# A change to a kernel

A Trainium2 kernel in Tile. Each change is traced through the code before it is run; then its result is given, and at the end why.

## The inputs

The reference program's inputs, by name, type and shape:

~~~text
x: float32 [8, 256, 256]
ctx_2048: float32 [8, 77, 512]
mask_BxS2_ik0: int32 [8, 77]
g_xattn: float32 [2]
g_ffn: float32 [2]
L0_xattn_b: float32 [1]
L0_ffn_gate_w: float32 [64, 256]
L0_ffn_gate_bias: float32 [64]
L0_ffn_Wg: float32 [64, 176, 256]
L0_ffn_Wu: float32 [64, 176, 256]
L0_ffn_Wd: float32 [64, 256, 176]
L0_ffn_Sg: float32 [352, 256]
L0_ffn_Su: float32 [352, 256]
L0_ffn_Sd: float32 [256, 352]
L1_xattn_w_qkv: float32 [768, 256]
L1_xattn_w_proj: float32 [256, 256]
L1_xattn_b_proj: float32 [256]
L1_ffn_norm_w: float32 [256]
L1_ffn_w1: float32 [1024, 256]
L1_ffn_w3: float32 [1024, 256]
L1_ffn_w2: float32 [256, 1024]
L1_ffn_gate_w: float32 [8, 256]
L1_ffn_a1: float32 [8, 16, 256]
L1_ffn_b1: float32 [8, 1024, 16]
L1_ffn_a3: float32 [8, 16, 256]
L1_ffn_b3: float32 [8, 1024, 16]
L1_ffn_a2: float32 [8, 16, 1024]
L1_ffn_b2: float32 [8, 256, 16]
~~~

## The kernel

This version passes the check below. Parts that the changes do not touch are left out, as marked.

~~~python
import numpy as np
from contextlib import ExitStack
import concourse.bass as bass
import concourse.tile as tile
from concourse import mybir
from concourse.masks import make_identity
from concourse._compat import with_exitstack
F32 = mybir.dt.float32
F32R = mybir.dt.float32r
BF = mybir.dt.bfloat16
F16 = mybir.dt.float16
I32 = mybir.dt.int32
# ... lines 13 to 15 left out
PSUM = bass.MemoryType.PSUM
P = 128
B, S, D = 8, 256, 256
T = B * S
NT = T // P
KC = 77
KP = 78
# ... lines 23 to 28 stand in the diff
EW = 4 * EI + 2 * D
RH, RL = 4, 6
SC0 = 32 ** -0.5
HB, PU = 0, 11
def bc(ap, shape):
    return ap.to_broadcast(shape)
class K:
    pass
def consts(k):
# ... lines 38 to 47 left out
    k.iota = cp.tile([P, NSP + U], F16, name="iota")
    nc.gpsimd.iota(k.iota, pattern=[[1, NSP + U]], base=0, channel_multiplier=0,
                   allow_small_or_imprecise_dtypes=True)
    k.tokid = cp.tile([P, NT], F32, name="tokid")
    nc.gpsimd.iota(k.tokid, pattern=[[P, NT]], base=0, channel_multiplier=1,
                   allow_small_or_imprecise_dtypes=True)
# ... lines 54 to 60 left out
    k.tg = cp.tile([P, 4], F32, name="tg")
# ... lines 62 to 64 left out
def lnstats(k, xt, pool, n=2):
    nc = k.nc
    st = pool.tile([P, n, 6], F32, name="lnst")
# ... lines 68 to 73 left out
    nc.vector.tensor_scalar(ve, mv[:, :, 1], 1e-5, None, ALU.add)
# ... lines 75 to 77 left out
def phase1(k, tc):
    nc = k.nc
    with ExitStack() as ctx:
# ... lines 81 to 86 stand in the diff
        psT = ctx.enter_context(tc.tile_pool(name="psT", bufs=1, space=PSUM))
        mski = wp.tile([1, B, KC], I32, name="mski")
        mskb = wp.tile([1, B, 4, KC], BF, name="mskb")
        gw = wp.tile([P, 2, E], F32, name="gw")
# ... lines 91 to 100 stand in the diff
        nc.scalar.dma_start(kst, k.kT)
        nc.sync.dma_start(mski, k.mask.rearrange("(o b) q -> o b q", o=1))
        nc.scalar.dma_start(vst, k.v)
        xload(1, 3)
        consts(k)
# ... lines 106 to 111 stand in the diff
                js = slice(32 * j, 32 * j + 32)
                nc.scalar.copy(kbd[b][js, :, j, :], kst[js, b])
            nc.gpsimd.memset(vaug[b][:, :, 32:33], 1.0)
            nc.gpsimd.tensor_copy(vaug[b][:, :, 0:32], vst[:, b].rearrange("q (h d) -> q h d", h=8))
        for j in range(2):
            nc.vector.tensor_scalar(mskb[:, :, j, :], mski, 1.0, 1e30, ALU.subtract, ALU.mult)
        nc.vector.tensor_copy(mskb[:, :, 2:4, :], mskb[:, :, 0:2, :])
        scq = wp.tile([P, 2, 4, E], F32, name="scq")
        gsx = wp.tile([P, 4, 16], F32, name="gsx")
# ... lines 121 to 124 left out
        st = {}
# ... lines 126 to 140 left out
        def turn(h, dst):
            tp = psT.tile([P, 2, S], F32, name="tp")
# ... lines 143 to 170 left out
        def turn_p(u):
            ee = st.pop(('ee', u))
            st['p', u] = []
            for g in range(2):
                pt = psP.tile([KC, 4, P], F32, name=f"pt{g}")
# ... lines 176 to 180 left out
        def pv(u):
            b, j = u // 2, u % 2
            p = st.pop(('p', u))
            o = psO.tile([P, 8, 33], F32, name="o")
            for hh in range(8):
                nc.tensor.matmul(o[:, hh, :], p[hh // 4][:, hh % 4, :], vaug[b][:, hh, :], start=True, stop=True)
            rc = sp.tile([P, 8], F32, name="rc")
            nc.vector.reciprocal(rc, o[:, :, 32])
            on = bp.tile([P, 8, 32], F32, name="on")
            nc.vector.scalar_tensor_tensor(on, o[:, :, 0:32], k.tg[:, 0:1], rc.unsqueeze(2).to_broadcast([P, 8, 32]), ALU.mult, ALU.mult)
# ... lines 191 to 197 stand in the diff
            lg = psT.tile([P, 2, E], F32, name="tp")
            for j in range(2):
                for c in range(2):
                    nc.tensor.matmul(lg[:, j, :], k.hT[:, c, b * S + j * P: b * S + (j + 1) * P], gw[:, c, :],
                                     start=(c == 0), stop=(c == 1))
            sl = scq[:, (b // 2) % 2, (b % 2) * 2:(b % 2) * 2 + 2, :]
            nc.scalar.activation(sl, lg, AF.Exp, scale=-1.0)
            nc.vector.tensor_scalar(sl, sl, 1.0, None, ALU.add)
            nc.vector.reciprocal(sl, sl)
        def s0(q):
# ... lines 208 to 230 left out
        def s1(q):
# ... lines 232 to 245 left out
        def s2(q):
            mk = st['mk']
            mx = bp.tile([P, 4, 8], F32, name="mx")
            rp = bp.tile([P, 4, E], F32, name="rp", bufs=1)
# ... lines 250 to 252 left out
            sel = k.sel[:, 4 * q:4 * q + 4, :]
            nc.vector.tensor_scalar(sel, rp, -2e38, None, ALU.is_lt)
            nc.vector.tensor_copy(selb[:, 4 * q:4 * q + 4, :], sel)
            rk = psT.tile([P, 4, E], F32, name="tp")
            for j in range(4):
# ... lines 258 to 260 left out
                nc.vector.tensor_tensor(cum[:, t + 1, :], cum[:, t, :], selb[:, t, :], ALU.add)
            nc.scalar.copy(k.rank[:, 4 * q:4 * q + 4, :], rk)
        def s3(q):
            ws = bp.tile([P, 4, E], F32, name="ws", bufs=1)
            nc.vector.tensor_tensor(ws, k.sel[:, 4 * q:4 * q + 4, :], scq[:, q % 2], ALU.mult)
            den = sp.tile([P, 4], F32, name="den")
            nc.vector.tensor_reduce(den, ws, AX.X, ALU.add)
# ... lines 268 to 293 stand in the diff
        for n in range(NT + 13):
            u, b = n, n // 2
            if u < NT:
                scores(u)
            if n % 2 == 0 and b + 1 < B:
                q0(b + 1)
                operands(b + 1)
            if 1 <= n <= NT:
                turn_p(n - 1)
            if 2 <= n <= NT + 1:
                pv(n - 2)
            if n % 2 == 1 and b + 1 < B:
                q1(b + 1)
# ... lines 307 to 322 stand in the diff
        nc.tensor.matmul(cnt, k.onesb, cend, start=True, stop=True)
        nbi = sp.tile([P, E], I32, name="nbi")
        nc.vector.tensor_scalar(nbi, cnt, 127.0, None, ALU.add)
# ... lines 326 to 330 left out
        nc.vector.tensor_tensor_scan(inc, k.ones64, nbf, 0.0, ALU.mult, ALU.add)
# ... lines 332 to 338 left out
        for q in range(4):
# ... lines 340 to 352 left out
            for t in range(4 * q, 4 * q + 4):
                a = op.tile([P, 8, NSP], F16, name="oa")
                nc.vector.tensor_tensor(a.rearrange("p j (c d) -> p j c d", d=2),
                                        io[:, U // 2:].unsqueeze(1).to_broadcast([P, 8, NSP // 2, 2]),
                                        hf[:, t].unsqueeze(2).to_broadcast([P, 8, NSP // 2, 2]), ALU.is_equal)
                o = op.tile([P, 8, P], F16, name="ob")
                nc.vector.tensor_tensor(o.rearrange("p j (c d) -> p j c d", d=2),
                                        io[:, 0:P // 2].unsqueeze(1).to_broadcast([P, 8, P // 2, 2]),
                                        lf[:, t].unsqueeze(2).to_broadcast([P, 8, P // 2, 2]), ALU.is_equal)
                ot = op.tile([P, 8, P], F16, name="ot")
                nc.scalar.activation(ot, o, AF.Copy, scale=k.tokid[:, t:t + 1])
# ... lines 364 to 369 stand in the diff
        nc.vector.tensor_single_scalar(k.nit, tot[:, 1:2], 2, ALU.arith_shift_right)
        nc.vector.tensor_single_scalar(tot[:, 1:2], k.nit, 2, ALU.arith_shift_left)
# ... lines 372 to 405 stand in the diff
    w = k.raw[0:EH, o + 4 * EI:o + EW].rearrange("p (c i) -> p c i", c=2)
    return (v, k.wguT[x]), (w, k.wdT[x])
def expert_parts(x, j):
    a = j * 2 * EI if j < 2 else 4 * EI + (j - 2) * D
    n = 2 * EI if j < 2 else D
    o = (x % RL) * EW
    return slice(0, P if j < 2 else EH), slice(a, a + n), slice(o + a, o + a + n)
def experts(k, tc):
    nc = k.nc
    with ExitStack() as ctx:
# ... lines 416 to 422 stand in the diff
        xh = s.tile([P, 2, P], F32R, name="xh")
        xl = s.tile([P, 2, P], F32R, name="xl")
        sg = s.tile([P, EI], F32, name="sg")
        hm = s.tile([P, EI], F32, name="hm")
# ... lines 427 to 429 left out
        tp = p.tile([P, 2, P], F32, name="tp")
        gu = [p.tile([P, 2 * EI], F32, name=f"gu{i}") for i in range(3)]
        hp = p.tile([EH, 2, P], F32, name="hp")
        yp = p.tile([P, D], F32, name="yp")
        z = s.tile([P, D], F32, name="z")
        nc.gpsimd.memset(z, 0.0)
        nc.vector.memset(hm, 0.0)
        nc.vector.memset(yp, 0.0)
        nc.gpsimd.memset(ys, 0.0)
        start = dict(pt=2, pg=3, ph=3, pd=4, as_=4, ax=3, ac=2, ah=4, ay=5, vm=4, vx=3, vh=4, gx=1, gy=3)
        S = {n: tc.alloc_semaphore("e_" + n) for n in list(start) + ["wa", "wv", "ix", "sz", "jp", "js"]}
        sgu = [tc.alloc_semaphore(f"e_gu{i}") for i in range(RL)]
        swd = [tc.alloc_semaphore(f"e_wd{i}") for i in range(RL)]
        sx = [tc.alloc_semaphore(f"e_x{i}") for i in range(U)]
        sy = [tc.alloc_semaphore(f"e_y{i}") for i in range(2)]
# ... lines 445 to 448 left out
        def counter(e, c):
            v = e.alloc_register("slot")
            e.reg_mov(v, c)
# ... lines 452 to 482 left out
        with tc.tile_critical(), nc.Block() as block:
            @block.sync
            def _(e):
# ... lines 486 to 491 left out
                with e.If(n < NIT):
                    c = e.alloc_register("zeroed")
                    e.reg_mov(c, 0)
                    with e.Fori(n, NIT, 1) as t:
                        e.reg_add(c, c, 16)
                        e.dma_start(k.yd[bass.ds(t * U * P + U * P, U * P), :].rearrange("(n p) d -> p n d", p=P),
                                    z.unsqueeze(1).to_broadcast([P, U, D])).then_inc(S["sz"], 16)
                    e.wait_ge(S["sz"], c)
                    e.sem_inc(S["js"], 1)
            @block.gpsimd
            def _(e):
# ... lines 503 to 509 stand in the diff
                    e.sem_inc(S["gx"], 1)
                def store(row, h, c):
                    e.wait_ge(S["ay"], c)
                    e.sem_inc(S["jp"], 1)
                    e.dma_start(k.yd[bass.ds(row, 2 * P), :].rearrange("(n p) d -> p n d", p=P),
                                ys[:, h * 2 * D:(h + 1) * 2 * D].rearrange("p (n d) -> p n d", n=2)).then_inc(sy[h], 16)
                def stored(h, c):
                    e.wait_ge(sy[h], c)
                    e.sem_inc(S["gy"], 2)
                e.tensor_copy(ix, k.idx[:, 0:U]).then_inc(S["ix"], 1)
# ... lines 520 to 524 left out
                with e.Fori(0, n, 1) as t:
                    c = e.snap(t * 16 + 16)
                    for u in range(U):
                        if u < U - 1:
                            ready(u + 1, c)
                        e.tensor_copy(ix[:, u:u + 1], k.idx[:, bass.ds(t * U + U + u, 1)]).then_inc(S["ix"], 1)
                        e.wait_ge(S["ix"], t * U + u + 2)
                        if u == 1:
                            stored(1, c)
                            store(t * U * P, 0, t * U + 5)
# ... lines 535 to 541 stand in the diff
                for u in range(1, U):
                    ready(u, n * 16 + 16)
                stored(1, n * 16 + 16)
                store(n * U * P, 0, n * U + 5)
                store(n * U * P + 2 * P, 1, n * U + 7)
# ... lines 547 to 549 left out
            def _(e):
                begin(e, "p")
                v, step = counter(e, 4)
                def rows():
                    for c in range(2):
                        i = e.transpose(tp[:, c, :], xs[:, c * P:(c + 1) * P], k.identf)
                    i.then_inc(S["pt"], 1)
                def hidden():
                    e.wait_ge(S["vm"], v)
                    for c in range(2):
                        i = e.transpose(hp[:, c, :], hm[:, c * EH:(c + 1) * EH], k.identf)
                    i.then_inc(S["ph"], 1)
                def down(x):
                    h = [wh[x % RH][0:EH, 4 * EI + c * D:4 * EI + (c + 1) * D] for c in range(2)]
                    l = [wl[x % RH][0:EH, 4 * EI + c * D:4 * EI + (c + 1) * D] for c in range(2)]
                    e.wait_ge(S["ah"], v)
                    for c in range(2):
                        e.matmul(yp, hh[:, c, :], h[c], start=(c == 0), stop=False)
                        e.matmul(yp, hh[:, c, :], l[c], start=False, stop=False)
                    e.wait_ge(S["vh"], v)
                    for c in range(2):
                        i = e.matmul(yp, hl[:, c, :], h[c], start=False, stop=(c == 1))
                    i.then_inc(S["pd"], 1)
                def slot(x, q):
                    h = [wh[x % RH][:, c * 2 * EI:(c + 1) * 2 * EI] for c in range(2)]
                    l = [wl[x % RH][:, c * 2 * EI:(c + 1) * 2 * EI] for c in range(2)]
                    e.wait_ge(S["ax"], v)
# ... lines 577 to 579 left out
                    e.wait_ge(S["vx"], v)
# ... lines 581 to 584 left out
                    i.then_inc(S["pg"], 1)
                    e.wait_ge(S["ay"], v)
                    e.wait_ge(S["ac"], v)
                    rows()
                    step()
                e.wait_ge(S["ac"], 3)
                rows()
                nest(e, slot, slot, down)
                hidden()
                e.wait_ge(S["ay"], v)
                step()
                down(E - 1)
            @block.scalar
            def _(e):
# ... lines 599 to 605 stand in the diff
                        return
                    if x >= RL and j % 2 == 0:
                        e.wait_ge((sgu if j == 0 else swd)[x % RL], 16 * (x // RL))
                    r, a, b = expert_parts(x, j)
                    e.activation(wh[x % RH][r, a], raw[r, b], AF.Copy).then_inc(S["wa"], 1)
                def split_rows(c):
                    e.wait_ge(S["pt"], c)
                    e.activation(xh, tp, AF.Copy).then_inc(S["ax"], 1)
                def take_rows(c, at):
                    e.wait_ge(S["gx"], c)
                    e.activation(xs, xg[:, at], AF.Copy).then_inc(S["ac"], 1)
                def put_y(at):
                    e.wait_ge(S["pd"], v)
                    e.wait_ge(S["gy"], v)
                    e.activation(ys[:, at], yp, AF.Copy).then_inc(S["ay"], 1)
# ... lines 621 to 642 stand in the diff
                def only(x):
                    part(x + 2, 2)
# ... lines 645 to 651 stand in the diff
                split_hidden()
                bump()
                put_y(place())
            @block.vector
# ... lines 656 to 661 stand in the diff
                    e.wait_ge(S["wa"], 4 * (x - 2) + j + 1)
                    r, a, b = expert_parts(x, j)
# ... lines 664 to 666 left out
                def split_rows(c):
                    e.wait_ge(S["ax"], c)
                    e.tensor_tensor(xl, tp, xh.bitcast(F32), ALU.subtract).then_inc(S["vx"], 1)
                def split_hidden():
                    e.wait_ge(S["ah"], v)
                    e.tensor_tensor(hl, hp, hh.bitcast(F32), ALU.subtract).then_inc(S["vh"], 1)
# ... lines 673 to 685 stand in the diff
                split_rows(4)
                nest(e, lambda x, q: slot(x, q, (x + 1, 3), (x + 2, 0)), slot,
                     second=lambda x, q: slot(x, q, (x + 2, 1), (x + 2, 2)), only=only)
                split_hidden()
def split(k, hi, lo, src, sc=1.0, eng='act'):
    nc = k.nc
    if eng == 'act':
        nc.scalar.activation(hi, src, AF.Copy, scale=sc)
    else:
        nc.vector.tensor_scalar(hi, src, sc, None, ALU.mult)
# ... lines 696 to 704 left out
def attn1(k, tc):
    nc = k.nc
    with ExitStack() as ctx:
        zp = ctx.enter_context(tc.tile_pool(name="az", bufs=2))
# ... lines 709 to 728 stand in the diff
        wqh = bp.tile([P, 2, 768], F32R, name="wqh", bufs=1)
        wql = bp.tile([P, 2, 768], F32R, name="wql", bufs=1)
        wph = zp.tile([P, 2, D], F32R, name="wph", bufs=1)
        wpl = zp.tile([P, 2, D], F32R, name="wpl", bufs=1)
        for c in range(2):
            wsrc = k.wqkvT.rearrange("(c p) o -> p c o", p=P)[:, c, :]
            s1 = rp[1].tile([P, 512], F32, name="pS", bufs=6)
            nc.sync.dma_start(s1, wsrc[:, 0:512])
            split(k, wqh[:, c, 0:512], wql[:, c, 0:512], s1)
            s2 = rp[1].tile([P, 512], F32, name="pS", bufs=6)
            nc.sync.dma_start(s2[:, 0:256], wsrc[:, 512:768])
            nc.sync.dma_start(s2[:, 256:512], k.wprojT.rearrange("(c p) o -> p c o", p=P)[:, c, :])
            split(k, wqh[:, c, 512:768], wql[:, c, 512:768], s2[:, 0:256])
            split(k, wph[:, c, :], wpl[:, c, :], s2[:, 256:512])
        gw1 = zp.tile([P, 2, 8], F32, name="gw1", bufs=1)
        nc.sync.dma_start(gw1, k.gate1T.rearrange("(c p) e -> p c e", p=P))
        nw = zp.tile([P, 2], F32, name="nw", bufs=1)
        nc.sync.dma_start(nw, k.normw.rearrange("(c p) -> p c", p=P))
        io8 = zp.tile([P, 8], F32, name="io8", bufs=1)
# ... lines 748 to 764 stand in the diff
            kTs.append(a)
            a = rp[i].tile([P, 8, S], F32R, name=f"qT{i}")
            qTs.append(a)
            a = rp[i].tile([P, 2, 16, 32], F32, name=f"va{i}")
            vas.append(a)
            a = rp[i].tile([P, 16, 32], F32, name=f"vc{i}")
            vcs.append(a)
        def ring(i, copy):
            for o in (32, 96):
                copy(kTs[i][o:o + 32].rearrange("p a b -> p (a b)"), k.onesb[o:o + 32, 0:1].to_broadcast([32, 8 * (KP + S)]))
            nc.vector.memset(vas[i], 0.0)
# ... lines 776 to 798 stand in the diff
                nc.sync.dma_start(dr[u], t.bitcast(F32).rearrange("p c q -> p (c q)"))
            for j, u in enumerate(order):
# ... lines 801 to 804 left out
        def split_(hi, lo, src, sc=1.0):
            nc.scalar.activation(hi, src, AF.Copy, scale=sc)
            yield
# ... lines 808 to 816 left out
        def prep(b):
# ... lines 818 to 825 left out
            def pd():
# ... lines 827 to 829 left out
            def p0():
# ... lines 831 to 838 left out
            def p1():
                h = st.pop((b, 'h'))
                tp = psM.tile([P, 2, S], F32, name="m")
# ... lines 842 to 853 left out
            def p2():
# ... lines 855 to 859 left out
            def p3():
# ... lines 861 to 863 left out
            def p4():
# ... lines 865 to 874 left out
        def smax(b, h, j):
            i = b % NB3
            r = 64 * (h % 2)
            s = psS.tile([P, KP + S], F32, name="s")
            nc.tensor.matmul(s, qTs[i][r:r + 48, h // 2, j * P:(j + 1) * P], kTs[i][r:r + 48, h // 2, :],
                             start=True, stop=True)
            nc.vector.tensor_reduce(st[b, 'mx'][:, j, h % 2, h // 2:h // 2 + 1], s, AX.X, ALU.max)
# ... lines 882 to 901 left out
        def scores(b, n):
# ... lines 903 to 907 left out
                sc = psT.tile([P, 2, S], F32, name="ss")[0:KC]
# ... lines 909 to 912 left out
            ss = psT.tile([P, 2, S], F32, name="ss")
# ... lines 914 to 937 left out
        def fin(b):
            xt = k.x1[:, 2 * b:2 * b + 2, :]
            L = []
            for j in range(2):
                o = zp.tile([P, 16, 16], F32, name="o")
                oh = zp.tile([P, 2, P], F32R, name="oh")
# ... lines 944 to 980 left out
            def f1():
                h = st.pop((b, 'f'))
                tp = psM.tile([P, 2, S], F32, name="m")
# ... lines 984 to 1003 left out
            def f3():
                yield
                e, t = st['fe'], 2 * b - 2
                sm = sp.tile([P, 4], F32, name="fsm", bufs=2)
# ... lines 1008 to 1023 left out
                oh = sp.tile([P, 8, 8], BF, name="foh", bufs=2)
# ... lines 1025 to 1029 left out
            def f4():
                ex = st['ex']
                for i in range(2):
# ... lines 1033 to 1037 left out
                    nc.scalar.copy(k.mk[:, 0:2, o:o + S], mp)
                wp_ = psM.tile([8, P], F32, name="m")
                nc.tensor.transpose(wp_, st['wn'].rearrange("p t k -> p (t k)"), k.identf)
                yield
                wt = sp.tile([8, P], F32, name="fwt", bufs=2)
                nc.scalar.copy(wt, wp_)
                nc.sync.dma_start(k.wd[2 * b - 2:2 * b + 2].rearrange("t k q -> (t k) q"), wt)
            (a0, a1, a2), (c0, c1, c2) = L
            return dict(b00=a0, b01=c0, b10=a1, b11=c1, b20=a2, b21=c2, f0=f0, f1=f1, f2=f2, f3=f3, f4=f4)
# ... lines 1047 to 1097 stand in the diff
                        if p == 'pd':
                            A[c] = prep(c)
                        new.append(A[c][p])
                for lag, ps in FS.items():
                    c = (n - lag) // 16 - 1
                    if (n - lag) % 16 == 0 and 0 <= c < B and (lag < 18 or c % 2):
# ... lines 1104 to 1108 left out
                if n >= 0:
                    b, s_ = n // 16, n % 16
                    if n + 20 < NG:
                        for j in range(2):
                            smax((n + 20) // 16, (n + 20) % 16, j)
                    if b + 1 < B and s_ == 14:
                        mf1(b + 1)
                    for c, j in (((0, 1), (1, 0)), ((1, 1),), ((2, 0), (2, 1)), ())[n % 4]:
                        if 0 <= n - 4 < NG:
                            pv((n - 4) // 16, (n - 4) % 16 // 4, c, j)
                    if n < NG:
                        scores(b, s_)
                    if n < NG and n % 4 == 3:
# ... lines 1122 to 1131 stand in the diff
            while live:
                live = [g for g in live if next(g, live) is not live]
def ffn1(k, tc):
    nc = k.nc
    FC = 8
    NG = T // 512
    with ExitStack() as ctx:
        p0, p1, p2, p3, p4 = [ctx.enter_context(tc.tile_pool(name=f"f{i}", bufs=1)) for i in range(5)]
        pso = ctx.enter_context(tc.tile_pool(name="fo", bufs=1, space=PSUM))
        psh = [ctx.enter_context(tc.tile_pool(name=f"fh{i}", bufs=2, space=PSUM)) for i in range(2)]
# ... lines 1142 to 1150 left out
                t = [k.fwp.tile([P, 1152], F32R, name="fst")[:, 0:1024].rearrange("p (c q) -> p c q", c=2) for i in range(2)]
# ... lines 1152 to 1161 left out
        def low(g):
            G[g]['rp'] = []
            th, tl = G[g]['t']
            for i in range(2):
                rp = psh[i if g else 0].tile([P, 512], F32, name=f"h{1 + 2 * i if g else 1}")
# ... lines 1167 to 1177 left out
                nc.vector.scalar_tensor_tensor(r, G[g]['rp'][i], 2.0, G[g]['md'] if d else k.mk[:, 0, sl], ALU.mult, ALU.mult)
# ... lines 1179 to 1208 left out
        def down(g, f):
            if f == 0:
                G[g]['op'] = pso.tile([P, 4, D], F32, name="op")
                G[g]['q'] = [psq.tile([P, 512], F32, name=f"q{i}") for i in range(2)]
            hp, aw = G[g][f]
            q, op_ = G[g]['q'], G[g]['op']
            at = p1.tile([P, 512], F32, name="at", bufs=1)
            nc.vector.tensor_tensor(at, aw[0][0], aw[1][0], ALU.add)
            ath = p1.tile([P, 512], F32R, name="ath", bufs=2)
            atl = p1.tile([P, 512], F32R, name="atl", bufs=2)
            split(k, ath, atl, at)
            for kk in range(2):
                mm3(k, q[kk], wh[f][:, 1024:1152], wl[f][:, 1024:1152], aw[kk][1], aw[kk][2],
                    start=(f == 0), stop=(f == FC - 1))
            for j in range(4):
                js = slice(j * P, (j + 1) * P)
                mm3(k, op_[:, j, :], ath[:, js], atl[:, js], wh[f][:, 768:1024], wl[f][:, 768:1024],
                    start=(f == 0 and j % 2 == 0), stop=False, skip_group_check=True)
# ... lines 1227 to 1271 left out
    t = k.fwp.tile([P, 1152], F32, name="fst")
# ... lines 1273 to 1281 left out
    u = k.fwp.tile([P, 768], F32, name="fst0", bufs=1)
# ... lines 1283 to 1287 left out
def body(ctx, tc, aps, out, dbg=None, upto=9):
# ... lines 1289 to 1292 left out
        setattr(k, n, a)
    k.cpool = ctx.enter_context(tc.tile_pool(name="cpool", bufs=1))
# ... lines 1295 to 1310 stand in the diff
        k.cum = rp.tile([P, NT + 1, E], BF, name="cum")
        k.rank = rp.tile([P, NT, E], F32, name="rank")
        k.pe = rp.tile([P, NT, E], F32, name="pe")
        k.nb = rp.tile([1, E], I32, name="nb")
# ... lines 1315 to 1322 stand in the diff
                nc.sync.dma_start(o, i)
        ew = c2.enter_context(tc.tile_pool(name="ew2", bufs=1))
        k.wh = [ew.tile([P, EW], F32R, name=f"wh{i}") for i in range(RH)]
# ... lines 1326 to 1333 left out
    k.fwp = ctx.enter_context(tc.tile_pool(name="fweights", bufs=2))
# ... lines 1335 to 1342 left out
    ctx = f('ctx_2048')
# ... lines 1344 to 1383 left out
~~~

## The check

Each version is built for the chip and then run in the instruction-level simulator with its race detector on. The run must end, and the outputs must be finite and agree with the reference within bounds. A version can fail by a data race, a semaphore race, a deadlock, NaN or inf, wrong values, a read of memory that it has not written, or a refusal by the build. The simulator fills memory that was never written with NaN and refuses most reads of bytes that still belong to an earlier tile. Tile gives a tile its slot at its first write; tiles of one tag take their slots in the order in which the code first writes them, while other ready work may be reordered; a deadlock over slots is found when the kernel is built. The race detector takes semaphore waits and drains, with what follows from them, as order. Queue order serves between TensorE's matmuls and transposes, except in the row-tile case below; on another engine it does not order a compute instruction's write after an earlier compute instruction's read, whatever the distance. It also counts as data races, when nothing orders them, two engines on one PSUM bank and 32-partition quadrant, reads included; two matmuls from different row tiles of one tiling mode into one bank and quadrant; and two Pool instructions in which different Q7 cores both read or both write the same 16 partitions, the cores being counted from each operand's start partition. A wait on an engine's compute instruction covers its earlier compute instructions. Most reads of SBUF or PSUM bytes last written under another tensor's name are refused, padding included.

## Change 1, to the kernel above

~~~diff
--- before.py
+++ after.py
@@ -23,6 +23,7 @@
 E, EI, TOPK = 64, 176, 8
 EH = EI // 2
 SI = 352
+DW = D + E
 U = 4
 NIT = ((T * TOPK + E * (P - 1)) // P + U - 1) // U
 NSP = (NIT + 1) * U
@@ -81,6 +82,7 @@
         wp = ctx.enter_context(tc.tile_pool(name="p1w", bufs=1))
         sp = ctx.enter_context(tc.tile_pool(name="p1s", bufs=4))
         bp = ctx.enter_context(tc.tile_pool(name="p1b", bufs=2))
+        ep = ctx.enter_context(tc.tile_pool(name="p1e", bufs=1))
         psS = ctx.enter_context(tc.tile_pool(name="psS", bufs=2, space=PSUM))
         psP = ctx.enter_context(tc.tile_pool(name="psP", bufs=1, space=PSUM))
         psO = ctx.enter_context(tc.tile_pool(name="psO", bufs=1, space=PSUM))
@@ -91,10 +93,10 @@
         gbias = wp.tile([P, E], F32, name="gbias")
         kbd, vaug = [], []
         for b in range(B):
-            kbd.append(wp.tile([P, 2, 4, KC], F32, name=f"kbd{b}"))
-            vaug.append(wp.tile([KC, 8, 33], F32, name=f"vaug{b}"))
-        kst = wp.tile([P, B, 2, KC], F32, name="kst")
-        vst = wp.tile([KC, B, D], F32, name="vst")
+            kbd.append(ep.tile([P, 2, 4, KC], F32, name=f"kbd{b}"))
+            vaug.append(ep.tile([KC, 8, 33], F32, name=f"vaug{b}"))
+        kst = ep.tile([P, B, 2, KC], F32, name="kst")
+        vst = ep.tile([KC, B, D], F32, name="vst")
         def xload(a, b):
             nc.sync.dma_start(k.x1[:, 2 * a:2 * b, :], k.x[a * S:b * S, :].rearrange("(n p) d -> p n d", p=P))
         xload(0, 1)
@@ -106,6 +108,7 @@
         nc.sync.dma_start(gw, k.gateT.rearrange("(c p) e -> p c e", p=P))
         nc.sync.dma_start(gbias, k.gb.partition_broadcast(P))
         xload(3, 8)
+        shared_load(k)
         def operands(b):
             nc.gpsimd.memset(kbd[b], 0.0)
             for j in range(4):
@@ -191,7 +194,7 @@
             nc.gpsimd.tensor_tensor(k.x1[:, u, :], on.rearrange("p h d -> p (h d)"), k.x1[:, u, :], ALU.add)
         def r0(b):
             h = st['h', b] = rows(b, "h1", None)
-            nc.sync.dma_start(k.hd[b * S:(b + 1) * S, :].rearrange("(n p) d -> p n d", p=P), h)
+            nc.sync.dma_start(k.hd[b * S:(b + 1) * S, 0:D].rearrange("(n p) d -> p n d", p=P), h)
         def r1(b):
             turn(st.pop(('h', b)), k.hT[:, :, b * S:(b + 1) * S])
         def r2(b):
@@ -268,26 +271,9 @@
             nc.vector.tensor_scalar(den, den, 1e-20, None, ALU.add)
             nc.vector.reciprocal(den, den)
             nc.vector.tensor_scalar(den, den, 2.5, k.tg[:, 2:3], ALU.mult, ALU.mult)
-            nc.vector.tensor_tensor(k.w64[:, 4 * q:4 * q + 4, :], ws, den.unsqueeze(2).to_broadcast([P, 4, E]), ALU.mult)
-        def s4(q):
-            ky = bp.tile([P, 4, E], F32, name="ky", bufs=1)
-            nc.vector.tensor_tensor(ky, k.sel[:, 4 * q:4 * q + 4, :], k.iota[:, 1:E + 1].unsqueeze(1).to_broadcast([P, 4, E]), ALU.mult)
-            e8 = bp.tile([P, 4, 8], F32, name="e8", bufs=1)
-            for j in range(4):
-                nc.vector.max(e8[:, j, :], ky[:, j, :])
-            nc.vector.tensor_scalar(k.eid[:, 4 * q:4 * q + 4], e8.unsqueeze(3).to_broadcast([P, 4, 8, 2]), -1.0, None, ALU.add)
-        def s5(t):
-            oh = k.rwp.tile([P, 8, E], F16, name="woh")
-            nc.vector.tensor_tensor(oh.rearrange("p j (c d) -> p j c d", d=2),
-                                    k.iota[:, 0:E].rearrange("p (c d) -> p c d", d=2).unsqueeze(1).to_broadcast([P, 8, E // 2, 2]),
-                                    k.eid[:, t].unsqueeze(2).to_broadcast([P, 8, E // 2, 2]), ALU.is_equal)
-            w = k.rwp.tile([P, 8, E], F32, name="wpr")
-            nc.gpsimd.tensor_tensor(w, oh, k.w64[:, t, :].unsqueeze(1).to_broadcast([P, 8, E]), ALU.mult)
-            n = E // 2
-            while n > 1:
-                nc.gpsimd.tensor_tensor(w[:, :, 0:n], w[:, :, 0:n], w[:, :, n:2 * n], ALU.add)
-                n //= 2
-            nc.gpsimd.tensor_tensor(k.wk[:, t, :], w[:, :, 0], w[:, :, 1], ALU.add)
+            w = bp.tile([P, 4, E], F32, name="w", bufs=1)
+            nc.vector.tensor_tensor(w, ws, den.unsqueeze(2).to_broadcast([P, 4, E]), ALU.mult)
+            nc.sync.dma_start(k.hd[q * 512:(q + 1) * 512, D:].rearrange("(n p) e -> p n e", p=P), w)
         q0(0)
         operands(0)
         q1(0)
@@ -307,16 +293,50 @@
             for lag, f in ((4, r0), (5, r1), (6, r2)):
                 if n >= lag and (n - lag) % 2 == 0 and (n - lag) // 2 < B:
                     f((n - lag) // 2)
-            for lag, f in ((9, s0), (10, s1), (11, s2), (12, s3), (13, s4)):
+            for lag, f in ((9, s0), (10, s1), (11, s2), (12, s3)):
                 if n >= lag and (n - lag) % 4 == 0 and (n - lag) // 4 < 4:
                     f((n - lag) // 4)
-        for t in range(NT):
-            s5(t)
+SCH = [(0, 118), (118, 118), (236, 116)]
+def shared_load(k):
+    nc = k.nc
+    k.sgu = [k.shp.tile([P, 2, SI], F32, name=f"sgu{c}") for c in range(2)]
+    k.sd = k.shp.tile([P, 3, D], F32, name="sd")
+    for c in range(2):
+        nc.sync.dma_start(k.sgu[c][:, 0, :], k.sgT[c * P:(c + 1) * P, :])
+        nc.sync.dma_start(k.sgu[c][:, 1, :], k.suT[c * P:(c + 1) * P, :])
+    for m, (o, n) in enumerate(SCH):
+        nc.sync.dma_start(k.sd[0:n, m, :], k.sdT[o:o + n, :])
+def shared(k, tp, psh, psy, g):
+    nc = k.nc
+    at = []
+    for m, (o, n) in enumerate(SCH):
+        gu = [psh.tile([P, 512], F32, name=f"g{w}") for w in range(2)]
+        for w in range(2):
+            for c in range(2):
+                nc.tensor.matmul(gu[w][0:n, :], k.sgu[c][:, w, o:o + n], k.hT[:, c, g * 512:(g + 1) * 512],
+                                 start=(c == 0), stop=(c == 1))
+        sg = tp.tile([P, 512], F32, name="sg", bufs=2)
+        nc.scalar.activation(sg[0:n], gu[0][0:n], AF.Silu)
+        up = tp.tile([P, 512], F32, name="up", bufs=2)
+        nc.scalar.activation(up[0:n], gu[1][0:n], AF.Copy, scale=k.tg[0:n, 2:3])
+        a = tp.tile([P, 512], F32, name=f"at{m}", bufs=2)
+        nc.gpsimd.tensor_tensor(a[0:n], sg[0:n], up[0:n], ALU.mult)
+        at.append(a)
+    y = tp.tile([P, 4, D], F32, name="y", bufs=2)
+    for j in range(4):
+        yp = psy.tile([P, D], F32, name="yp")
+        for m, (o, n) in enumerate(SCH):
+            nc.tensor.matmul(yp, at[m][0:n, j * P:(j + 1) * P], k.sd[0:n, m, :], start=(m == 0), stop=(m == 2))
+        nc.scalar.copy(y[:, j], yp)
+    nc.gpsimd.dma_start(out=k.x1[:, 4 * g:4 * g + 4, :], in_=y, accum_op=ALU.add)
 def dispatch(k, tc):
     nc = k.nc
     with ExitStack() as ctx:
         sp = ctx.enter_context(tc.tile_pool(name="ds", bufs=1))
         op = ctx.enter_context(tc.tile_pool(name="do", bufs=3))
+        tp = ctx.enter_context(tc.tile_pool(name="dt", bufs=1))
+        psh = ctx.enter_context(tc.tile_pool(name="dpg", bufs=2, space=PSUM))
+        psy = ctx.enter_context(tc.tile_pool(name="dpy", bufs=2, space=PSUM))
         ps = ctx.enter_context(tc.tile_pool(name="dps", bufs=1, space=PSUM))
         cend = k.cum[:, NT, :]
         cnt = ps.tile([P, E], F32, name="cnt")
@@ -364,6 +384,8 @@
                 for j in range(8):
                     nc.tensor.matmul(ip, ot[:, j], a[:, j], start=(t == 0 and j == 0), stop=(t == NT - 1 and j == 7))
         nc.vector.tensor_copy(k.idx, ip)
+        for g in range(T // 512):
+            shared(k, tp, psh, psy, g)
         tot = sp.tile([1, 2], I32, name="tot")
         nc.vector.tensor_copy(tot[:, 0:1], inc[0:1, E - 1:E])
         nc.vector.tensor_scalar(tot[:, 1:2], inc[0:1, E - 1:E], U - 1.0, None, ALU.add)
@@ -372,34 +394,6 @@
         nc.vector.tensor_tensor(tot[:, 1:2], tot[:, 1:2], tot[:, 0:1], ALU.subtract)
         nc.vector.tensor_copy(k.nb, nbi[0:1, :])
         nc.vector.tensor_tensor(k.nb[:, E - 1:E], nbi[0:1, E - 1:E], tot[:, 1:2], ALU.add)
-SCH = [(0, 118), (118, 118), (236, 116)]
-def shared(k, tiles, gq):
-    nc = k.nc
-    at = {}
-    L = []
-    def hidden(m, o, n):
-        at[m] = tiles(m)
-        gp, up = tiles("gp"), tiles("up")
-        for w, pt in ((0, gp), (1, up)):
-            for c in range(2):
-                nc.tensor.matmul(pt[0:n, :], k.sgu[c][:, w, o:o + n], k.hT[:, c, gq * 512:(gq + 1) * 512],
-                                 start=(c == 0), stop=(c == 1))
-                yield
-        sg = tiles("sg")
-        nc.scalar.activation(sg[0:n, :], gp[0:n, :], AF.Silu)
-        nc.vector.tensor_tensor(at[m][0:n, :], sg[0:n, :], up[0:n, :], ALU.mult)
-    def down(j):
-        yp = tiles("yp")
-        for m, (o, n) in enumerate(SCH):
-            nc.tensor.matmul(yp, at[m][0:n, j * P:(j + 1) * P], k.sd[m][0:n, :], start=(m == 0), stop=(m == 2))
-        xr = k.x1[:, 4 * gq + j, :]
-        nc.vector.scalar_tensor_tensor(xr, yp, k.tg[:, 2:3], xr, ALU.mult, ALU.add)
-        yield
-    for m, (o, n) in enumerate(SCH):
-        L.append(lambda m=m, o=o, n=n: hidden(m, o, n))
-    for j in range(4):
-        L.append(lambda j=j: down(j))
-    return L
 def expert_load(k, x):
     o = (x % RL) * EW
     v = k.raw[:, o:o + 4 * EI].rearrange("p (c i) -> p c i", c=2)
@@ -416,7 +410,7 @@
         s = ctx.enter_context(tc.tile_pool(name="ex", bufs=1))
         p = ctx.enter_context(tc.tile_pool(name="exp", bufs=1, space=PSUM))
         wh, wl, raw = k.wh, k.wl, k.raw
-        xg = s.tile([P, U * D], F32, name="xg")
+        xg = s.tile([P, U * DW], F32, name="xg")
         ys = s.tile([P, U * D], F32, name="ys")
         ix = s.tile([P, U], I32, name="ix")
         xs = s.tile([P, D], F32, name="xs")
@@ -503,7 +497,7 @@
                 begin(e, "g")
                 n = e.value_load(k.nit[0:1, 0:1], min_val=1, max_val=NIT)
                 def gather(u):
-                    e.indirect_dma_start(out=xg[:, u * D:(u + 1) * D], out_offset=None, in_=k.hd,
+                    e.indirect_dma_start(out=xg[:, u * DW:(u + 1) * DW], out_offset=None, in_=k.hd,
                                          in_offset=bass.IndirectOffsetOnAxis(ap=ix[:, u:u + 1], axis=0)).then_inc(sx[u], 16)
                 def ready(u, c):
                     e.wait_ge(sx[u], c)
@@ -535,7 +529,7 @@
                         if u == 3:
                             stored(0, c)
                             store(t * U * P + 2 * P, 1, t * U + 7)
-                        e.wait_ge(S["ac"], t * U + u + 3)
+                        e.wait_ge(S["vm"], t * U + u + 5)
                         e.sem_inc(S["jp"], 1)
                         gather(u)
                     ready(0, c + 16)
@@ -599,7 +593,7 @@
                 begin(e, "a")
                 v, step = counter(e, 4)
                 ro = e.alloc_register("ring")
-                e.reg_mov(ro, 2 * D)
+                e.reg_mov(ro, 2)
                 e.activation(dum, k.identf[:, 0:1], AF.Silu)
                 def part(x, j):
                     if x >= E:
@@ -621,22 +615,21 @@
                 def split_hidden():
                     e.wait_ge(S["ph"], v)
                     e.activation(hh, hp, AF.Copy).then_inc(S["ah"], 1)
-                def place():
-                    return bass.ds(e.snap(ro, min_val=0, max_val=(U - 1) * D), D)
+                def place(w=D):
+                    return bass.ds(e.snap(ro, min_val=0, max_val=U - 1) * w, D)
                 def bump():
                     step()
-                    e.reg_add(ro, ro, D)
-                    e.reg_alu(ro, ro, U * D - 1, ALU.bitwise_and)
+                    e.reg_add(ro, ro, 1)
+                    e.reg_alu(ro, ro, U - 1, ALU.bitwise_and)
                 def slot(x, q, p0=None, p1=None):
-                    at = place()
-                    put_y(at)
+                    put_y(place())
                     split_hidden()
                     if p0:
                         part(*p0)
                     e.wait_ge(S["pg"], v)
                     e.activation(sg, gu[q][:, 0:EI], AF.Silu).then_inc(S["as_"], 1)
                     split_rows(v)
-                    take_rows(v, at)
+                    take_rows(v, place(DW))
                     bump()
                     if p1:
                         part(*p1)
@@ -645,7 +638,7 @@
                     part(x + 2, 3)
                 take_rows(2, slice(0, D))
                 split_rows(3)
-                take_rows(3, slice(D, 2 * D))
+                take_rows(3, slice(DW, DW + D))
                 nest(e, lambda x, q: slot(x, q, (x + 2, 0), (x + 2, 1)), slot,
                      second=lambda x, q: slot(x, q, (x + 2, 2), (x + 2, 3)), only=only)
                 put_y(place())
@@ -656,6 +649,8 @@
             def _(e):
                 begin(e, "v")
                 v, step = counter(e, 5)
+                ro = e.alloc_register("ring")
+                e.reg_mov(ro, 0)
                 def part(x, j):
                     if x < 2 or x >= E:
                         return
@@ -673,13 +668,16 @@
                 def slot(x, q, p0=None, p1=None):
                     split_hidden()
                     e.wait_ge(S["as_"], v)
-                    e.tensor_tensor(hm, sg, gu[q][:, EI:2 * EI], ALU.mult).then_inc(S["vm"], 1)
+                    w = xg[:, bass.ds(e.snap(ro, min_val=0, max_val=U - 1) * DW + D + x, 1)]
+                    e.scalar_tensor_tensor(hm, sg, w, gu[q][:, EI:2 * EI], ALU.mult, ALU.mult).then_inc(S["vm"], 1)
                     split_rows(v)
                     if p0:
                         part(*p0)
                     if p1:
                         part(*p1)
                     step()
+                    e.reg_add(ro, ro, 1)
+                    e.reg_alu(ro, ro, U - 1, ALU.bitwise_and)
                 def only(x):
                     part(x + 2, 1)
                     part(x + 2, 2)
@@ -709,20 +707,11 @@
         sp = ctx.enter_context(tc.tile_pool(name="as", bufs=4))
         rp = {i: ctx.enter_context(tc.tile_pool(name=f"a{i}", bufs=1)) for i in (1, 0, 2)}
         bp = ctx.enter_context(tc.tile_pool(name="ab", bufs=2))
-        yp = ctx.enter_context(tc.tile_pool(name="ay", bufs=4))
         dp = ctx.enter_context(tc.tile_pool(name="ad", bufs=2, space=bass.MemoryType.DRAM))
         psM = ctx.enter_context(tc.tile_pool(name="aM", bufs=2, space=PSUM))
         psS = ctx.enter_context(tc.tile_pool(name="aS", bufs=3, space=PSUM))
         psT = ctx.enter_context(tc.tile_pool(name="aT", bufs=2, space=PSUM))
         psV = ctx.enter_context(tc.tile_pool(name="aV", bufs=1, space=PSUM))
-        sw = [k.fwp.tile([P, 1152], F32, name="fst") for c in range(2)] + [k.fwp.tile([P, 768], F32, name="fst0", bufs=1)]
-        k.sgu = [t[:, 0:2 * SI].rearrange("p (w i) -> p w i", w=2) for t in sw[0:2]]
-        k.sd = [sw[0][:, 704:960], sw[1][:, 704:960], sw[2][:, 0:256]]
-        for c in range(2):
-            nc.sync.dma_start(k.sgu[c][:, 0, :], k.sgT[c * P:(c + 1) * P, :])
-            nc.sync.dma_start(k.sgu[c][:, 1, :], k.suT[c * P:(c + 1) * P, :])
-        for m, (o, n) in enumerate(SCH):
-            nc.sync.dma_start(k.sd[m][0:n, :], k.sdT[o:o + n, :])
         bpr = zp.tile([P, D], F32, name="bpr", bufs=1)
         nc.sync.dma_start(bpr, k.bproj.partition_broadcast(P))
         nc.vector.tensor_scalar(bpr, bpr, k.tg[:, 1:2], None, ALU.mult)
@@ -748,17 +737,8 @@
         nc.vector.tensor_copy(io8, k.iota[:, 0:8])
         st = {}
         pcs = [rp[1].tile([P, 2, S], F32, name=f"pc{i}") for i in range(3)]
-        def shtiles(n):
-            if n in ("gp", "up"):
-                st['m'] = st.get('m', 0) + 1
-                return psM.tile([P, 512], F32, name="m") if st['m'] % 4 > 1 else psT.tile([P, 512], F32, name="ss")
-            if n in (0, 1, 2):
-                return pcs[n].rearrange("p a b -> p (a b)")
-            if n == "yp":
-                return psS.tile([P, D], F32, name="s")
-            return zp.tile([P, 512], F32, name="h")
         NB3 = 3
-        LEAD = 54
+        LEAD = 70
         kTs, qTs, vas, vcs = [], [], [], []
         for i in range(NB3):
             a = rp[i].tile([P, 8, KP + S], F32R, name=f"kT{i}")
@@ -776,23 +756,17 @@
             nc.vector.memset(vas[i][:, :, :, 16:17], 1.0)
             nc.vector.memset(vcs[i], 0.0)
             nc.vector.memset(vcs[i][:, :, 16:17], 1.0)
+        turns = [0, 1, 2, 0, 1, 3] * 4
+        for t in range(2, NT, 2):
+            turns += [t, t + 1, t + 2, t + 3][:NT - t] * 4
+        seen = [0] * NT
         def gather(i):
-            t, j = i // 8, i % 8
-            yg = st['y', i] = yp.tile([P, D], F32, name="yg")
-            nc.gpsimd.indirect_dma_start(out=yg, out_offset=None, in_=k.yd,
-                                         in_offset=bass.IndirectOffsetOnAxis(ap=k.posi[:, t, j:j + 1], axis=0))
-        def take(i):
-            t, j = i // 8, i % 8
-            yg = st.pop(('y', i))
-            if i >= LEAD and j > 5:
-                nc.scalar.activation(yg, yg, AF.Copy, scale=k.wk[:, t, j:j + 1])
-                nc.gpsimd.tensor_tensor(k.x1[:, t, :], yg, k.x1[:, t, :], ALU.add)
-            else:
-                nc.vector.scalar_tensor_tensor(k.x1[:, t, :], yg, k.wk[:, t, j:j + 1], k.x1[:, t, :], ALU.mult, ALU.add)
-        def combine(b):
-            for i in range(16 * b, 16 * b + 16):
-                gather(i)
-                take(i)
+            t = turns[i]
+            j = seen[t]
+            seen[t] += 1
+            nc.gpsimd.indirect_dma_start(out=k.x1[:, t, :], out_offset=None, in_=k.yd,
+                                         in_offset=bass.IndirectOffsetOnAxis(ap=k.posi[:, t, j:j + 1], axis=0),
+                                         compute_op=ALU.add)
         def spread(dst, hi, lo, n, nm, order):
             dr = dp.tile([2, P, n], F32, name="sp" + nm)
             for u, t in enumerate((hi, lo)):
@@ -1047,51 +1021,34 @@
         def run(*pieces):
             for p in pieces:
                 list(p() or ())
-        sh = [shared(k, shtiles, g) for g in range(4)]
-        def mixed(pieces, sm):
-            for p in pieces:
-                for _ in p():
-                    for h, j in sm[:2]:
-                        smax(h // 16, h % 16, j)
-                    del sm[:2]
         head = [(h, j) for h in range(20) for j in range(2)]
-        sm0, sm1 = head[:32], head[32:]
         A = {0: prep(0), 1: prep(1)}
         ring(0, nc.scalar.copy)
+        ring(1, nc.scalar.copy)
+        ring(2, nc.vector.tensor_copy)
+        for i in range(LEAD - 14):
+            gather(i)
         with tc.manual_schedule(engines={mybir.EngineType.PE}):
-            run(A[0]['pd'])
-            combine(0)
-            run(*sh[0], A[0]['p0'], A[1]['pd'])
-            combine(1)
-            ring(1, nc.scalar.copy)
-            ring(2, nc.vector.tensor_copy)
-            run(*sh[1][0:2], A[0]['p1'], sh[1][2], A[0]['p2'], A[0]['p3'], *sh[1][3:], A[0]['p4'], A[1]['p0'])
-            combine(2)
-            run(sh[2][0], A[1]['p1'])
-            mixed(sh[2][1:3], sm0)
-            run(A[1]['p2'], A[1]['p3'])
-            mixed(sh[2][3:] + sh[3][0:1], sm0)
-            mixed(sh[3][1:2], sm0)
-            assert not sm0
+            run(A[0]['pd'], A[0]['p0'], A[1]['pd'], A[0]['p1'], A[0]['p2'], A[0]['p3'], A[0]['p4'])
+            run(A[1]['p0'], A[1]['p1'])
+            for h, j in head[:32]:
+                smax(h // 16, h % 16, j)
             mf0(0)
-            run(A[1]['p4'], sh[3][2])
+            run(A[1]['p2'], A[1]['p3'], A[1]['p4'])
             mf1(0)
-            mixed(sh[3][3:], sm1)
-            assert not sm1
+            for h, j in head[32:]:
+                smax(h // 16, h % 16, j)
         for t in pcs:
             nc.gpsimd.memset(t[64:128], 0.0)
         PS = {-14: 'pd', -6: 'p0', -2: 'p1', -1: 'p2', 3: 'p3', 7: 'p4'}
         FS = {4: ['b00'], 5: ['b01'], 8: ['b10', 'b11'], 11: ['b20', 'b21'], 12: ['f0'], 16: ['f1'], 17: ['f2'], 18: ['f3'], 24: ['f4']}
         F, live = {}, []
         NG = 16 * B
-        for i in range(48, LEAD):
-            gather(i)
-            take(i)
-        for i in range(LEAD, LEAD + 4):
-            gather(i)
         with tc.manual_schedule(engines={mybir.EngineType.PE}):
             for n in range(-14, NG + 25):
                 new = []
+                if n + LEAD < len(turns):
+                    gather(n + LEAD)
                 for lag, p in PS.items():
                     c = (n - lag) // 16 + 2
                     if (n - lag) % 16 == 0 and c < B:
@@ -1122,10 +1079,6 @@
                         pv(b, s_ // 4, 0, 0)
                     if b + 1 < B and s_ == 12:
                         mf0(b + 1)
-                    if n + LEAD < NG:
-                        take(n + LEAD)
-                        if n + LEAD + 4 < NG:
-                            gather(n + LEAD + 4)
                     if n == 16:
                         k.fw = [ffn1_weights(k, f) for f in range(2)]
                 live = [g for g in live if next(g, live) is not live]
@@ -1295,16 +1248,13 @@
     k.dpool = ctx.enter_context(tc.tile_pool(name="dpool", bufs=1, space=bass.MemoryType.DRAM))
     pp = ctx.enter_context(tc.tile_pool(name="persist", bufs=1))
     k.hT = k.ts = pp.tile([P, 2, T], F32, name="hT")
-    k.wk = pp.tile([P, NT, 8], F32, name="wk")
     k.x1 = pp.tile([P, NT, D], F32, name="x1")
     k.posi = pp.tile([P, NT, 8], I32, name="posi")
-    k.hd = k.dpool.tile([T, D], F32, name="hd")
+    k.hd = k.dpool.tile([T, DW], F32, name="hd")
     k.wd = k.dpool.tile([NT, 2, P], F32, name="wd")
     k.yd = k.dpool.tile([(NIT + 1) * U * P, D], F32, name="yd")
     with ExitStack() as c2:
         rp = c2.enter_context(tc.tile_pool(name="route", bufs=1))
-        k.w64 = rp.tile([P, NT, E], F32, name="w64")
-        k.eid = rp.tile([P, NT, 8, 2], F16, name="eid")
         k.v8 = rp.tile([P, NT, 8], F32, name="v8")
         k.sel = rp.tile([P, NT, E], F32, name="sel")
         k.selb = rp.tile([P, NT, E], BF, name="selb")
@@ -1315,8 +1265,8 @@
         k.nit = rp.tile([1, 1], I32, name="nit")
         k.idx = rp.tile([P, NSP], I32, name="idx")
         ew = c2.enter_context(tc.tile_pool(name="ew", bufs=1))
-        k.rwp = c2.enter_context(tc.tile_pool(name="rw", bufs=2))
         k.raw = ew.tile([P, RL * EW], F32, name="raw")
+        k.shp = c2.enter_context(tc.tile_pool(name="shw", bufs=1))
         phase1(k, tc)
         for x in range(RL):
             for o, i in expert_load(k, x):
~~~

### Trace

1. Hunks in order.
- Constants: `DW = D + E` = 320.
- phase1: pool `ep` takes kbd, vaug, kst and vst from `wp`; `shared_load(k)` is added; `r0` writes `hd[..., 0:D]`; s3 makes tile `w` and stores it to `hd[..., D:]`; s4 and s5 are removed.
- `shared` moves into dispatch, with PSUM pools dpg (tags g0, g1, 2 bufs) and dpy (yp, 2 bufs), SBUF pool dt, and an accumulating DMA into `k.x1`.
- experts: `xg` becomes U*DW wide; gathers write DW columns; Pool waits on `S["vm"], t * U + u + 5` instead of `S["ac"], t * U + u + 3`; the scalar ring counts slots; vector gets a ring `ro` and a `scalar_tensor_tensor` with a weight column of xg.
- attn1: shared work is removed; `gather(i)` accumulates rows straight into `k.x1`; LEAD is 70.
- body: wk, w64, eid and the rw pool go; `hd` is [T, DW]; the shw pool comes.

2. Do the hd columns have writers? s3 runs for q = 0..3 and stores rows q*512 to q*512+511, columns 256..319; r0 covers columns 0..255 for every b. All [T, 320] entries are written. `w` has den multiplied by 2.5 and `k.tg[:, 2:3]`, as before. s3's lag 12 is within n ≤ 28. Closed by `w` being full [P, 4, E].

3. Is shared legal? Each `gu[w]` is 512 fp32, one bank; g0 and g1 at two bufs take 4 banks, yp takes 2, leaving 2 for dps, whose tags are partly left out. `a` on Pool reads sg and up, both SBUF; Pool touches no PSUM. The casts are fp32 to fp32. `k.sd[0:n, m, :]` reads only loaded rows (118, 118, 116). `accum_op` is issued from gpsimd, and the Trainium skill ties accumulate during DMA to SWDGE. These operands hold up.

4. Is SBUF space at risk? New: shw 5632 + 3072 = 8704 bytes; dt 4096 + 4096 + 12288 + 8192 = 28672 during dispatch only; xg grows by 4*64*4 = 1024. w64, eid, wk and rw go. The whole total cannot be formed from the printed lines.

5. The attn1 gather list: the first part has 24 entries, t = 2..12 gives 6*16 = 96, t = 14 gives 8; total 128. Tiles t = 0 and 1 get 8 each in the first part; 2 and 3 get 4 plus 4; 4 and 5 get 4 in block t = 2 and 4 in block t = 4. So `seen` ends at 8 for each. The first loop emits 0..55, and n = -14 emits 56. prep(2), whose p0 comes at n = -6, needs t = 4 and 5, complete within the first 24 + 32 = 56 gathers. Counts agree, and Tile orders the accumulates on one x1 slice.

6. Vector's new read in experts: `scalar_tensor_tensor(hm, sg, w, gu[q]...)` has one PSUM tensor input, one SBUF tensor and an SBUF [P, 1] pointer; legal. Is the gather complete by then? Slot s waits `as_`; scalar's `as_` of slot s stands after `take_rows` of slot s rows, which waited on gx. Ordered. The ring starts at 0 and masks with 3, so slot s reads part s % 4, matching gather(u). Correct address.

7. Does the new Pool wait protect the overwrite? vm starts at 4 and each vector slot adds 1, so slot s brings it to s + 5. Pool waits `t * U + u + 5`, that is until slot s = tU + u has read its weight. gather(u) then overwrites a part that is finished with. No race here.

8. Can Pool still feed scalar in time? The gx increments come only from `ready`. gx starts at 1. The prologue (left out) must hold ready(0, 16), since `take_rows(2, ...)` needs gx 2 and the loop's first call is ready(1). In trip t = 0:
- u = 0: ready(1), gx = 3; wait vm ≥ 5.
- u = 1: ready(2), gx = 4; wait vm ≥ 6.
- u = 2: ready(3), gx = 5; wait vm ≥ 7.
- u = 3: no ready (`if u < U - 1`); wait vm ≥ 8; gather(3).
- after the u loop: `ready(0, c + 16)`, gx = 6.

9. Scalar side: v starts at 4. Slot 0 runs as_ (to 5), then `take_rows(4)`, needing gx 4; slot 1 needs gx 5; slot 2 needs gx 6. In slot 0, as_ precedes take_rows, so vm reaches 5 before gx 4 is needed, and Pool goes on to ready(2). Slot 1 likewise: vm 6, then ready(3) gives gx 5. Slot 2: as_ reaches 7, vm 7, Pool passes u = 2 and enters u = 3. Scalar now sits in `take_rows(6, ...)` at `e.wait_ge(S["gx"], 6)`.

10. Who supplies gx 6? Only `ready(0, c + 16)`, behind Pool's wait for vm ≥ 8. vm 8 is slot 3's. Vector's slot 3 has `e.wait_ge(S["as_"], 8)`, and that increment is scalar's in slot 3, behind the blocked take_rows of slot 2 in the same instruction stream. So Pool waits on vector, vector on scalar, scalar on Pool.

11. Could the old wait have had the same cycle? Its u = 3 value was ac ≥ 6. ac starts at 2: take_rows(2) gives 3, take_rows(3) gives 4, slot 0 gives 5, slot 1 gives 6. It was met after slot 1's take, before slot 2 needed gx 6. The lead of two slots was what broke the ring; the new wait removes it for the last u.

12. Might hidden lines escape this? `nest` decides which experts the slots serve, but each scalar slot takes rows before the next slot's as_, and the value_load has min_val 1, so trip 0 with four slots always runs. An extra ready in the prologue would contradict the counts in the loop and the tail (ready 1, 2, 3 after `n` trips).

13. The semaphores inside `tile_critical` are hand-written, so the build's slot check would not need to see it; the simulator stops with all engines waiting. Ranking: the cycle of steps 8 to 10 is certain on every schedule, in the first trip. Space and dps banks are unresolved but show no fault. The forecast is a hang in experts at slot 2.

Verdict before the run: it deadlocks (chance of passing: 4 in 100).

### Result

The version deadlocked.

~~~text
DeadlockException: Deadlock detected!
simulate(): machine quiescent with 18 timeline(s) still parked — deadlock:
  Core 0: DVE waits for ACT, ACT waits for PL, PL waits for DVE.
  The program has branches, so an instruction said to be still to come may never run.
  Core 0: DVE is stuck at I-16719 (TensorTensor, kernel.py:667): e_ah (Sem107) is 4 and must be >= 5. ACT I-10194 (Activation, kernel.py:617) would add 1, but comes 2 instructions after I-37633, where ACT is stuck; 256 more instructions would add to it.
  Core 0: ACT is stuck at I-37633 (FusedRegOps, just before kernel.py:614): e_gy (Sem113) is 3 and must be >= 4. PL I-2578 (EventSemaphore, just before kernel.py:508) would add 2, but comes 7 instructio
~~~

## Trying a fix

The message puts DVE at `e_ah` >= 5, ACT at `e_gy` 3 of 4 and PL waiting for DVE; it is cut before Pool's entry. This is slot 0, earlier than step 10's cycle. At t = 0, u = 0 Pool waits for `vm` >= 5, which vector gives in slot 0, after `ah` 5. Scalar's `split_hidden` gives `ah` 5 after `put_y`, which needs `gy` 4, and `gy` grows only in Pool's `stored(1, c)` at u = 1. The changed Pool wait set it off. Moving stores alone would leave step 10's cycle. The weights need storage that outlives the gather's part: scalar copies all 64 columns into a four-part ring before counting `ac`, and Pool waits for `ac` again. Delaying gathers instead would mean renumbering them across trips.

~~~diff
--- before.py
+++ after.py
@@ -414,4 +414,5 @@
         ys = s.tile([P, U * D], F32, name="ys")
         ix = s.tile([P, U], I32, name="ix")
+        xw = s.tile([P, U * E], F32, name="xw")
         xs = s.tile([P, D], F32, name="xs")
         xh = s.tile([P, 2, P], F32R, name="xh")
@@ -530,5 +531,5 @@
                             stored(0, c)
                             store(t * U * P + 2 * P, 1, t * U + 7)
-                        e.wait_ge(S["vm"], t * U + u + 5)
+                        e.wait_ge(S["ac"], t * U + u + 3)
                         e.sem_inc(S["jp"], 1)
                         gather(u)
@@ -606,6 +607,7 @@
                     e.wait_ge(S["pt"], c)
                     e.activation(xh, tp, AF.Copy).then_inc(S["ax"], 1)
-                def take_rows(c, at):
+                def take_rows(c, at, src, dst):
                     e.wait_ge(S["gx"], c)
+                    e.activation(xw[:, dst], xg[:, src], AF.Copy)
                     e.activation(xs, xg[:, at], AF.Copy).then_inc(S["ac"], 1)
                 def put_y(at):
@@ -616,6 +618,6 @@
                     e.wait_ge(S["ph"], v)
                     e.activation(hh, hp, AF.Copy).then_inc(S["ah"], 1)
-                def place(w=D):
-                    return bass.ds(e.snap(ro, min_val=0, max_val=U - 1) * w, D)
+                def place(w=D, o=0, n=D):
+                    return bass.ds(e.snap(ro, min_val=0, max_val=U - 1) * w + o, n)
                 def bump():
                     step()
@@ -630,5 +632,5 @@
                     e.activation(sg, gu[q][:, 0:EI], AF.Silu).then_inc(S["as_"], 1)
                     split_rows(v)
-                    take_rows(v, place(DW))
+                    take_rows(v, place(DW), place(DW, D, E), place(E, 0, E))
                     bump()
                     if p1:
@@ -637,7 +639,7 @@
                     part(x + 2, 2)
                     part(x + 2, 3)
-                take_rows(2, slice(0, D))
+                take_rows(2, slice(0, D), slice(D, DW), slice(0, E))
                 split_rows(3)
-                take_rows(3, slice(DW, DW + D))
+                take_rows(3, slice(DW, DW + D), slice(DW + D, 2 * DW), slice(E, 2 * E))
                 nest(e, lambda x, q: slot(x, q, (x + 2, 0), (x + 2, 1)), slot,
                      second=lambda x, q: slot(x, q, (x + 2, 2), (x + 2, 3)), only=only)
@@ -669,5 +671,5 @@
                     split_hidden()
                     e.wait_ge(S["as_"], v)
-                    w = xg[:, bass.ds(e.snap(ro, min_val=0, max_val=U - 1) * DW + D + x, 1)]
+                    w = xw[:, bass.ds(e.snap(ro, min_val=0, max_val=U - 1) * E + x, 1)]
                     e.scalar_tensor_tensor(hm, sg, w, gu[q][:, EI:2 * EI], ALU.mult, ALU.mult).then_inc(S["vm"], 1)
                     split_rows(v)
~~~

Pool's waits are the old ones, so both cycles go. Vector's wait for `as_` covers the weight copy made two slots earlier. Scalar reuses a part in slot s + 2, after the `ph` of slot s + 1, which likely follows slot s's `vm` through PE's `hidden`, whose call in a slot is left out. The ring adds 1024 bytes per partition and extra snapped values on scalar. The larger risk is a second fault in the accumulating gathers of attn1, which have not yet run. Chance of passing: 77 in 100.

The patched version passed the check.

The run confirms that both cycles are gone and that no race shows on the `xw` ring; that `ph` orders its reuse was a guess at left-out lines, and no chip ran it. It is a cure: the weights outlive `xg`'s part. It gives up Pool's `vm` wait. "`gy` grows only in Pool's `stored(1, c)` at u = 1" is false: `stored(0, c)` at u = 3 adds too; u = 1 is only the first.

## Why change 1 failed

The deciding rule, from code and message, is that a wait cannot be met by an instruction queued behind it, on its own engine or through others. Before the change Pool's first such wait asked for `ac` 3, which `take_rows(2, ...)` meets before any slot, so Pool reached its first `stored`. The Trainium skill's hang guidance lists unsatisfiable semaphore waits, so a chip would hang too (not run).

The trace in hindsight. The outcome was reached by a partly wrong cause: steps 8 to 10 blamed the right wait but followed `gx` and missed `gy`. Step 9, "Slot 0 runs as_ (to 5)": `put_y` comes first and needs gy 4 against 3, so as_ stays 4. Step 11, "removes it for the last u", is true but too narrow: at every u the new wait asks for slot tU + u, the old one for slot tU + u - 2. Step 13, "a hang in experts at slot 2": slot 0, so the cycle of steps 8 to 10 is never reached. That cycle would close if both `stored` calls were moved ahead of the `vm` waits that block them (not run); the patched version lacks it, since ac 6 comes from scalar's slot 1. Steps 8 and 12 rest on a left-out prologue. The space and bank doubts of steps 3 and 4 are settled: the program was built and ran.

To carry over. When a wait in a hand-synchronised loop is moved to a later producer, run the first trip, slot by slot from slot 0, through every wait that stands before that producer on each engine, store handshakes included, and see whether any needs an increment queued behind the new wait.
